# A change to a kernel

A Trainium2 kernel in raw Bass for eight cores. Each change is traced through the code before it is run; then its result is given, and at the end why.

## The inputs

The reference program's inputs, by name, type and shape, before any split over the cores:

~~~text
L0_attn_hidden_states: float32 [4, 2048, 4096]
L0_attn_Wq: float32 [4096, 4096]
L0_attn_Wk: float32 [4096, 1024]
L0_attn_Wv: float32 [4096, 1024]
L0_attn_Wo: float32 [4096, 4096]
L0_ffn_gate_qweight: int32 [4096, 1376]
L0_ffn_gate_scales: float32 [32, 11008]
L0_ffn_gate_qzeros: int32 [32, 1376]
L0_ffn_up_qweight: int32 [4096, 1376]
L0_ffn_up_scales: float32 [32, 11008]
L0_ffn_up_qzeros: int32 [32, 1376]
L0_ffn_down_qweight: int32 [11008, 512]
L0_ffn_down_scales: float32 [86, 4096]
L0_ffn_down_qzeros: int32 [86, 512]
~~~

## The kernel

This version passes the check below. Parts that the changes do not touch are left out, as marked.

~~~python
import numpy as np
from contextlib import ExitStack
import concourse.bass as bass
import concourse.mybir as mybir
from concourse.bass_utils import run_bass_kernel_spmd
F32 = mybir.dt.float32
BF16 = mybir.dt.bfloat16
I32 = mybir.dt.int32
I16 = mybir.dt.int16
ALU = mybir.AluOpType
AF = mybir.ActivationFunctionType
AX = mybir.AxisListType
# ... lines 13 to 22 left out
GROUPS = ([("V", 0, False), ("K", 0, False), ("K", 1, False), ("V", 1, False),
           ("K", 0, True), ("V", 0, True)] + [("Q", c, True) for c in range(4)]
          + [("K", 1, True), ("V", 1, True)] + [("Q", c, True) for c in range(4, 8)])
SLAB_OF = [2, 0, 1, 3, 0, 2, 4, 5, 6, 7, 1, 3, 8, 9, 10, 11]
TILES = ([(g, t) for t0 in (0, 4) for g in (0, 1) for t in range(t0, t0 + 4)]
         + [(g, t) for g in range(2, len(GROUPS)) for t in range(8)])
NT = len(TILES)
RING = 13
TILES += [(g, t) for g in range(len(GROUPS), len(GROUPS) + 8) for t in range(8)]
K_LIST = [i for i in range(NT) if GROUPS[TILES[i][0]][0] == "K"]
V_LIST = [i for i in range(NT) if GROUPS[TILES[i][0]][0] == "V"]
Q_LIST = [i for i in range(NT) if GROUPS[TILES[i][0]][0] == "Q"]
E_LIST = [i for i in range(NT) if GROUPS[TILES[i][0]][0] != "V"]
KT_LIST = [i for i in K_LIST if GROUPS[TILES[i][0]][2] or TILES[i][1] == 7]
KN = {i: n for n, i in enumerate(K_LIST)}
VN = {i: n for n, i in enumerate(V_LIST)}
QN = {i: n for n, i in enumerate(Q_LIST)}
EN = {i: n for n, i in enumerate(E_LIST)}
KTN = {i: n for n, i in enumerate(KT_LIST)}
BN = {i: n + 1 for n, i in enumerate(i for i in range(NT) if i not in QN)}
NB = len(BN)
ST_SLOT = {i: 15 + n if n < 8 else i + 1 for n, i in enumerate(V_LIST[:16])}
NG = len(GROUPS) + 8
NLY = 11
GU = ([(f, h) for h in range(2) for f in range(2)]
# ... lines 48 to 63 left out
HP = [(0, 8), (8, 16), (16, 24), (24, 32), (32, 35), (35, 40), (40, 48), (48, 51), (51, 56), (56, 64),
      (64, 72), (72, 80), (80, 86)]
def ring_use(n):
    return n // RING + (1 if n % RING >= 8 else 0)
# ... lines 68 to 73 left out
def build_program():
    nc = bass.Bass("TRN2", target_bir_lowering=False)
    es = ExitStack()
    def din(name, shape, dty):
        return nc.dram_tensor(name, shape, dty, kind="ExternalInput").ap()
    def dint(name, shape, dty):
        return nc.dram_tensor(name, shape, dty, kind="Internal").ap()
# ... lines 81 to 96 left out
    out = nc.dram_tensor("out", [M, 4096], F32, kind="ExternalOutput").ap()
    e_sp = dint("e_sp", [2, 2, 8, 512], F32)
    o_sp = dint("o_sp", [7, 2, 128, 4, 512], BF16)
# ... lines 100 to 107 left out
    oT = [sb("oT0", [128, 8, 4, 512], BF16, XT), sb("oT1", [128, 8, 4, 512], BF16, XT + 32768)]
# ... lines 109 to 120 left out
    ring = [sb(f"ring{i}", [128, 4, 512], BF16, RG + 4096 * i) for i in range(RING)]
    ly = ([sb(f"ly{i}", [128, 512], F32, R2 + 58368 + 2048 * i) for i in range(3)]
          + [sb(f"ly{i}", [128, 512], F32, WW + 23808 + 2048 * (i - 3)) for i in range(3, 5)]
          + [sb(f"ly{i}", [128, 512], F32, RG + 40960 + 2048 * (i - 5)) for i in range(5, NLY)])
# ... lines 125 to 127 left out
    koT = sb("koT", [128, 4, 1024], BF16, R2)
    skT = sb("skT", [128, 4, 1088], BF16, R2 + 8192)
    vv = sb("vv", [128, 8, 512], BF16, R2 + 16896)
    eG = sb("eG", [128, 8, 512], BF16, R2 + 25088)
    ko = sb("ko", [128, 8, 512], BF16, R2 + 33280)
    qT = [sb(f"qT{i}", [128, 512], BF16, R2 + 41472 + 1024 * i) for i in range(3)]
    sqT = [sb(f"sqT{i}", [128, 512], BF16, R2 + 44544 + 1024 * i) for i in range(2)]
# ... lines 135 to 150 left out
    ident = sb("ident", [128, 128], BF16, WW)
# ... lines 152 to 157 left out
    skTh = sb("skTh", [128, 8, 64], BF16, WW + 3840)
# ... lines 159 to 161 left out
    sqr = [sb(f"sqr{i}", [128, 512], BF16, WW + 11520 + 1024 * i) for i in range(2)]
    qtr = [sb(f"qtr{i}", [128, 512], BF16, WW + 13568 + 1024 * i) for i in range(2)]
# ... lines 164 to 166 left out
    xr = [sb(f"xr{i}", [128, 512], F32, WW + 6912 + 2048 * i) for i in range(2)]
    junk = [sb(f"junk{i}", [128, 512], BF16, WW + 11520 + 1024 * i) for i in range(4)]
    junk2 = [sb(f"junk2{i}", [128, 512], BF16, WW + 19712 + 1024 * i) for i in range(4)]
    Y = [sb(f"Y{i}", [128, 512], F32, WW + 15616 + 2048 * i) for i in range(4)]
# ... lines 171 to 173 left out
    dss = [sb(f"dss{i}", [128, 7, 128], BF16, WW + 19712 + 1792 * i) for i in range(2)]
    X1 = ([sb(f"X1{i}", [128, 512], F32, WW + 15616 + 2048 * i) for i in range(2)]
          + [sb(f"X1{i}", [128, 512], F32, WW + 23808 + 2048 * (i - 2)) for i in range(2, 4)])
    st = sb("st", [128, 2, 8, 8], F32, WW + 27904)
    lnp = [sb(f"lnp{i}", [128, 8, 7], F32, WW + 3072 + 256 * i) for i in range(2)]
# ... lines 179 to 202 stand in the diff
    d_c, d_cb = sem("d_c"), sem("d_cb")
    d_xp = [sem(f"d_xp{i}") for i in range(8)]
    d_xq = [sem(f"d_xq{i}") for i in range(4)]
    d_xm1 = [sem(f"d_xm1{i}") for i in range(8)]
    d_ring = [sem(f"d_ring{i}") for i in range(RING)]
    d_elst, d_el = sem("d_elst"), [sem(f"d_el{i}") for i in range(4)]
    d_ost = [sem("d_ost0"), sem("d_ost1")]
    d_oT = [sem("d_oT0"), sem("d_oT1")]
    d_xr = [sem("d_xr0"), sem("d_xr1")]
    d_yst = [sem(f"d_yst{i}") for i in range(4)]
# ... lines 213 to 219 stand in the diff
    d_out0, d_out1 = sem("d_out0"), sem("d_out1")
    def hb_at(k0, k1):
        b, at = (0, 0) if k0 < 35 else ((1, 35) if k0 < 51 else (2, 51))
        return hb[b][:, k0 - at:k1 - at, :]
    def kind(i):
        return GROUPS[TILES[i][0]][0] if 0 <= i < NT else None
    def main(i):
        return GROUPS[TILES[i][0]][2]
    def col(i):
# ... lines 229 to 234 stand in the diff
            return el[:, 0, kv // 4, kv % 4, 7:8]
        return el[:, 1, kv // 4, kv % 4, tok(i) - 1:tok(i)]
    def pe_program(t):
        def gsum(i):
            t.wait_ge(dv_bank, BN[i])
            if i >= 8:
                t.wait_ge(ac_G, KN[i])
                nq = sum(1 for q in Q_LIST if q < i)
                if nq:
                    t.wait_ge(dv_snm, nq)
            t.matmul(bank(i if i < 8 else 3), Uc[:], ga[i % 2][:], start=True, stop=True).then_inc(pe_G, 1)
        def dense_mm(i, c, b):
            g, tt = TILES[i]
            w_ = ring[(8 * g + c) % RING] if g else first_w[c]
            for j in range(4 * c, 4 * c + 4):
                if i >= NT:
                    x = oT[tt // 4][:, c, tt % 4, (j % 4) * 128:(j % 4 + 1) * 128]
                else:
                    x = (xt if main(i) else xp)[tt // 4][:, j, (tt % 4) * 128:(tt % 4 + 1) * 128]
                mm = t.matmul(bank(b), x, w_[:, j % 4, :], start=(j == 0), stop=(j == 31))
            return mm
        def dense(i):
            g, tt = TILES[i]
# ... lines 258 to 264 stand in the diff
                t.wait_ge(dv_bank, BN[i - 2])
            for c in range(8):
                if tt == 0:
                    n = 8 * g + c
                    t.wait_ge(d_ring[n % RING], 16 * ring_use(n))
                if i == 32:
                    t.wait_ge(d_xp[c], 32)
                elif i == 36:
                    t.wait_ge(d_xm1[c], 32)
                if i in (NT, NT + 4) and c == 0:
                    t.wait_ge(d_oT[tt // 4], 112)
                if NT <= i < NT + 8 and c == 7:
                    t.wait_ge(ac_O, 57 + tt)
                mm = dense_mm(i, c, i % 2)
                if i >= 8 * NG - 4 and c % 2 == 0:
                    row_quarter(4 * (i - 8 * NG + 4) + c // 2)
                if c == 7:
# ... lines 282 to 306 stand in the diff
            t.wait_ge(ac_G, 4)
            t.wait_ge(dv_bank, BN[i])
            if n:
                t.wait_ge(dv_Tp, n)
            v_ = vh[:, n // 8, :] if tt == 7 else vr[n if n < 8 else n % 2][:]
            for h in range(4):
# ... lines 313 to 342 stand in the diff
                              skT[:, col(i) % 4, tt * 128:tt * 128 + 192], start=True, stop=True)
# ... lines 344 to 349 stand in the diff
                mm = t.matmul(ps[:, 5, h * 128:(h + 1) * 128], Pm[n % 2][:, h, 128:256], ident[:],
                              start=False, stop=True, skip_group_check=True)
            mm.then_inc(pe_PB, 1)
            for h in range(4):
                mm = t.matmul(ps[:, 6, h * 64:(h + 1) * 64], Pm[n % 2][:, h, 0:128], ident[:, 0:64],
                              start=True, stop=True)
            if tt < 7:
                if n // 8 * 7 + tt:
                    t.wait_ge(dv_T, n // 8 * 7 + tt)
                mm = t.matmul(ps[:, 4, 384:512], ko[:, tt, kv * 128:(kv + 1) * 128],
                              vv[:, tt, kv * 128:(kv + 1) * 128], start=True, stop=True)
            mm.then_inc(pe_VB, 1)
        def outputs(i):
            n, tt, kv = QN[i], tok(i), col(i) % 4
            t.wait_ge(dv_PT, n + 1)
            t.wait_ge(ac_PTp, n + 1)
            t.matmul(bank(7), vv[:, tt, kv * 128:(kv + 1) * 128], PT[n % 2][:], start=True, stop=True)
            vp = vh[:, col(i) // 4, :] if tt == 0 else vv[:, tt - 1, :]
            t.matmul(bank(7).rearrange("p (h q) -> p h q", h=4)[:, :, 0:64],
                     vp[:, kv * 128:(kv + 1) * 128], PTp[n % 2][:],
                     start=False, stop=True, skip_group_check=True)
            t.matmul(bank(7), Sb[n % 2][:], qT[n % 3][:], start=False, stop=True,
                     skip_group_check=True).then_inc(pe_O, 1)
        def post(i):
            if kind(i - 4) == "Q":
                outputs(i - 4)
            if kind(i - 3) == "Q":
# ... lines 377 to 392 stand in the diff
                t.wait_ge(dv_row, r + 1)
                t.wait_ge(ac_row, r + 1)
            if r:
                t.wait_ge(ac_te if q % 2 else dv_te, (n - 4) // 2 + 1)
            tb = ps[:, 4 + q, :].bitcast(BF16)
            for j in range(8):
                mm = t.transpose(tb[:, j * 128:(j + 1) * 128],
                                 xrow[r % 4][:].rearrange("t a b -> t (a b)")
                                 .rearrange("t (p j) -> t j p", j=32)[:, 8 * q + j, :], ident[:])
            mm.then_inc(pe_x1, 1)
        for c in range(8):
            t.wait_ge(d_xp[c], 16)
            t.wait_ge(d_xm1[c], 16)
            for i in range(8):
                if i == 4:
                    t.wait_ge(d_ring[(8 + c) % RING], 16)
                mm = dense_mm(i, c, i)
                if c == 7:
                    mm.then_inc(pe_dense, 1)
        for c in range(8):
            if c % 2 == 0:
                t.wait_ge(d_xq[c // 2], 16)
            for i in range(8, 12):
                if c == 0:
                    t.wait_ge(dv_bank, BN[i - 8])
                mm = dense_mm(i, c, i - 8)
                if c == 7:
                    mm.then_inc(pe_dense, 1)
            if c % 2 == 1:
                t.wait_ge(d_c, 48)
                gsum(4 + c // 2)
# ... lines 424 to 431 stand in the diff
            b = 2 * ((u + 1) % 4)
            t.wait_ge(dv_ws, f + 1)
            if u < 3:
                t.wait_ge(dv_te, (8, 15, 16)[u])
                t.wait_ge(ac_te, (8, 15, 16)[u])
            elif u == 3:
                t.wait_ge(dv_bank, NB + 64)
            for mat in range(2):
# ... lines 440 to 444 left out
                for kt in range(32):
                    if u == 0 and kt % 4 == 2:
                        row_quarter(16 + 8 * mat + kt // 4)
                    mm = t.matmul(bank(b + mat), ws[f % 4][:, mat * 33 + kt, :], x1T[half][:, kt, :],
                                  start=(kt == 0), stop=(kt == 31))
                mm.then_inc(pe_gu, 1)
        def down_mm(G, tt, c, kt):
            return t.matmul(bank(down_bank(G, tt)), hb_at(kt, kt + 1)[:, 0, tt * 128:(tt + 1) * 128],
                            wd[(11 * G + c) % 4][:, :, kt - CH[c][0], :], start=(kt == 0), stop=(kt == NF - 1))
        for G in range(16):
            for c, (k0, k1) in enumerate(CH):
                q = 11 * G + c
                if G == 15 and c >= 8:
                    continue
                t.wait_ge(d_wd[q % 4], 16 * (q // 4 + 1))
                for kt in range(k0, k1):
# ... lines 461 to 467 stand in the diff
                        elif kt == 0:
                            t.wait_ge(dv_y2, 4 * (G - 2) + tt + 1)
                        mm = down_mm(G, tt, c, kt)
                        if kt == NF - 1:
                            mm.then_inc(pe_dn, 1)
                        elif kt == k1 - 1 and tt == 3:
                            mm.then_inc(pe_wd, 1)
        for tt in range(4):
            for c in range(8, 11):
# ... lines 477 to 479 left out
                for kt in range(*CH[c]):
                    mm = down_mm(15, tt, c, kt)
            mm.then_inc(pe_dn, 1)
    def dve_program(v):
        step = Count()
        def heads(b):
            return bank(b).rearrange("p (h d) -> p h d", h=4)
        def stat_of(what, i):
            return stat[:, what, i % 2, :]
        def negmax(i):
            v.wait_ge(pe_dense, i + 1)
            return v.tensor_reduce(out=stat_of(0, i), in_=heads(bank_of(i)), axis=AX.X, op=ALU.max, negate=True)
        def rope_products(i):
            Ab, Bb = (A_m, B_m) if main(i) else (A_p, B_p)
            tt = tok(i) if main(i) else 8
            src = heads(bank_of(i))
            cs = cos[:, tt, :].unsqueeze(1).broadcast_to([128, 8, 64])
            sn = sin[:, tt, :].unsqueeze(1).broadcast_to([128, 4, 64])
            dst = Bb[:].rearrange("p (h d) -> p h d", h=4)
            v.wait_ge(d_c, 48)
            v.tensor_tensor(out=Ab[:].rearrange("p (e d) -> p e d", e=8),
                            in0=bank(bank_of(i)).rearrange("p (e d) -> p e d", e=8), in1=cs, op=ALU.mult)
            v.scalar_tensor_tensor(out=dst[:, :, 0:64], in0=src[:, :, 64:128], scalar=-1.0, in1=sn,
                                   op0=ALU.mult, op1=ALU.mult)
            return v.tensor_tensor(out=dst[:, :, 64:128], in0=src[:, :, 0:64], in1=sn, op=ALU.mult)
        def rope_sum(i):
            Ab, Bb = (A_m, B_m) if main(i) else (A_p, B_p)
            return v.tensor_tensor(out=sqr[i % 2][:], in0=Ab[:], in1=Bb[:], op=ALU.add)
        def k_front(i):
            if i not in KTN:
                negmax(i).then_inc(dv_nm, 1)
                return
            negmax(i)
            if KTN[i]:
                v.wait_ge(dv_sk, KTN[i])
            rope_products(i).then_inc(dv_nm, 1)
        def k_gate(i):
# ... lines 517 to 523 stand in the diff
            v.scalar_tensor_tensor(out=ga[i % 2][:], in0=bank(bank_of(i)), scalar=0.0, in1=ga[i % 2][:],
                                   op0=ALU.min, op1=ALU.subtract).then_inc(dv_bank, 1)
        def k_norm(i):
            n = KN[i]
            v.wait_ge(ac_e, EN[i] + 1)
            v.reciprocal(out=stat_of(2, i), in_=stat_of(1, i)).then_inc(dv_step, 1)
# ... lines 530 to 532 left out
            dst = ko if main(i) else ko_p
            if 8 <= n < 16:
                v.wait_ge(pe_D, n - 7)
            for h in range(4):
                s = slice(h * 128, (h + 1) * 128)
                ins = v.scalar_tensor_tensor(out=dst[:, tok(i), s], in0=ek[i % 2][:, s],
# ... lines 539 to 558 stand in the diff
        def v_evac(i):
            n, tt = VN[i], tok(i)
            v.wait_ge(pe_dense, i + 1)
            if main(i):
                if n == 24:
                    v.wait_ge(pe_O, 32)
                dst = vv[:, tt, :]
            elif tt == 7:
                dst = vh[:, n // 8, :]
            else:
                if n >= 8:
                    v.wait_ge(pe_D, n - 1)
                dst = vr[n if n < 8 else n % 2][:]
            v.tensor_scalar(out=dst, in0=bank(bank_of(i)), scalar1=0.5, scalar2=0.0,
                            op0=ALU.mult, op1=ALU.add).then_inc(dv_bank, 1)
        def pre_state(i):
            n, tt, kc = VN[i], tok(i), VN[i] // 8
            v.wait_ge(pe_D, n + 1)
            if tt == 0:
                v.tensor_copy(out=Ts[:, kc * 4:kc * 4 + 4, :], in_=heads(6)).then_inc(dv_Tp, 1)
                return
            v.wait_ge(d_el[kc], 16 * tt)
            v.wait_ge(dv_Tp, n)
            for h in range(4):
                ins = v.scalar_tensor_tensor(out=Ts[:, kc * 4 + h, :], in0=Ts[:, kc * 4 + h, :],
                                             scalar=el[:, 0, kc, h, tt - 1:tt],
                                             in1=ps[:, 6, h * 128:(h + 1) * 128],
                                             op0=ALU.mult, op1=ALU.add)
            ins.then_inc(dv_Tp, 1)
        def s_mask(i):
            n = QN[i]
            mk = maskF if tok(i) == 0 else maskN
            v.wait_ge(pe_S, n + 1)
            if n:
                v.wait_ge(ac_se, n)
            for b in range(2):
                ins = v.scalar_tensor_tensor(
                    out=sws[:, 2 * b:2 * b + 2, :].rearrange("p h c -> p (h c)"),
                    in0=ps[:, 3 + b, 0:384], scalar=SCALE, in1=mk[:], op0=ALU.mult, op1=ALU.add)
            ins.then_inc(dv_step, 1)
            return step.next()
        def s_negmax(i, at):
            v.wait_ge(dv_step, at)
            v.tensor_reduce(out=stat_of(3, i), in_=sws[:], axis=AX.X, op=ALU.max,
                            negate=True).then_inc(dv_snm, 1)
        def s_norm(i):
            n = QN[i]
            v.wait_ge(ac_se, n + 1)
# ... lines 607 to 613 left out
        def pt_mask(i):
            n = QN[i]
            v.wait_ge(pe_PB, n + 1)
            if n >= 2:
                v.wait_ge(pe_O, n - 1)
            v.tensor_tensor(out=PT[n % 2][:].rearrange("p (h q) -> p h q", h=4), in0=heads(5),
                            in1=cmask[:].unsqueeze(1).broadcast_to([128, 4, 128]),
                            op=ALU.mult).then_inc(dv_PT, 1)
# ... lines 622 to 628 stand in the diff
            n = QN[i]
            kv = col(i) % 4
            v.wait_ge(ac_e, EN[i] + 1)
# ... lines 632 to 637 stand in the diff
                                             scalar=stat[:, 2, i % 2, h:h + 1],
                                             in1=eG[:, tok(i), kv * 128:(kv + 1) * 128],
                                             op0=ALU.mult, op1=ALU.mult)
            ins.then_inc(dv_q, 1)
        def state(i):
            n = QN[i]
            kv = col(i)
            v.wait_ge(pe_VB, n + 1)
            v.wait_ge(ac_Sb, n + 1)
            if tok(i):
                v.wait_ge(dv_T, n // 8 * 7 + tok(i))
            v.wait_ge(d_el[kv // 4], 128)
            v.wait_ge(d_el[2 + kv // 4], 128)
            v.scalar_tensor_tensor(out=Ts[:, kv, :], in0=Ts[:, kv, :], scalar=el_before(i),
                                   in1=ps[:, 4, 384:512], op0=ALU.mult, op1=ALU.add).then_inc(dv_T, 1)
        def q_slot(i):
            at = None
            if kind(i - 2) == "Q":
                at = s_mask(i - 2)
            if kind(i) == "Q":
                negmax(i)
            if at is not None:
                s_negmax(i - 2, at)
            if kind(i) == "Q":
                if QN[i]:
                    v.wait_ge(dv_sq, QN[i])
                rope_products(i).then_inc(dv_nm, 1)
            if kind(i - 3) == "Q":
                pt_mask(i - 3)
            if at is not None:
                s_norm(i - 2)
            if kind(i) == "Q":
                q_sum(i)
                q_norm(i)
            if kind(i - 3) == "Q" and tok(i - 3) < 7:
# ... lines 673 to 691 left out
        for i in range(12, NT):
            if kind(i) == "V":
                v_evac(i)
            if kind(i) == "K":
                k_front(i)
            q_slot(i)
            if kind(i - 1) == "K" and i > 12:
# ... lines 699 to 706 stand in the diff
            if i == 34:
                v.wait_ge(d_cb, 64)
                halo(0)
                for b in range(2):
                    ins = v.memset(Pm[b][:, :, 0:64], 0.0)
            if i == 84:
                halo(1)
        def dq(f, p):
# ... lines 715 to 731 left out
            elif p < 6:
# ... lines 733 to 758 left out
        def row_pieces(r):
# ... lines 760 to 762 left out
            for g in (0, 2, 4, 5, 6):
                n = 7 * r + g
                v.wait_ge(d_ly[n % NLY], 16 * (n // NLY + 1))
                ins = v.tensor_scalar(out=xrow[r % 4][:, 4 * g:4 * g + 4, :].rearrange("p a b -> p (a b)"),
                                      in0=ly[n % NLY][:], scalar1=lnp[0][:, r, 2:3],
                                      scalar2=lnp[0][:, r, 4:5], op0=ALU.add, op1=ALU.mult)
            ins.then_inc(dv_row, 1)
        def row_evac(r):
            for q in (0, 2):
                v.wait_ge(pe_x1, 4 * r + q + 1)
                v.tensor_copy(out=x1T[r // 4][:, 8 * q:8 * q + 8, r % 4 * 128:(r % 4 + 1) * 128],
                              in_=ps[:, 4 + q, :].bitcast(BF16).rearrange("p (j t) -> p j t", j=8)
# ... lines 775 to 778 left out
        for w in range(64):
            i = NT + w
            if w < 4:
                q_slot(i)
            v.wait_ge(pe_dense, i + 1)
            v.wait_ge(d_xr[w % 2], 16 * (w // 2 + 1))
            if w >= 4:
                v.wait_ge(d_yst[w % 4], 16 * (w // 4))
# ... lines 787 to 793 stand in the diff
                v.wait_ge(ac_O, 64)
                v.wait_ge(d_ost[0], 16 * 28)
                v.wait_ge(d_ost[1], 16 * 28)
            if 8 <= w < 28:
                dq((w - 8) // 10, (w - 8) % 10)
# ... lines 799 to 805 left out
        def h_mult(u):
# ... lines 807 to 810 left out
            v.tensor_tensor(out=hst[u % 4][:], in0=bank(2 * ((u + 1) % 4) + 1), in1=SG[u % 2][:],
# ... lines 812 to 844 left out
        for f in range(2, NF):
            h_mult(UO[f, 0])
            if down_tile_at(f) is not None:
# ... lines 848 to 861 left out
        for z in range(64):
            G, tt = z // 4, z % 4
# ... lines 864 to 867 left out
            v.tensor_tensor(out=yrow[tt][:, 512 * (G % 8):512 * (G % 8) + 512], in0=bank(down_bank(G, tt)),
                            in1=X1[tt][:], op=ALU.add).then_inc(dv_y2, 1)
            if G == 15:
                row_var(1, 4 + tt, dv_st2, ac_sq2)
                out_rows(4 + tt)
            elif z == 31:
# ... lines 874 to 876 left out
    def act_program(a):
        step = Count()
        def exps(i):
            a.wait_ge(dv_nm, EN[i] + 1)
            for h in range(4):
                s = slice(h * 128, (h + 1) * 128)
                ins = a.activation(out=ek[i % 2][:, s], in_=ps[:, bank_of(i), s], func=AF.Exp,
# ... lines 884 to 886 left out
        def k_front(i):
            exps(i)
            g = ga[i % 2]
            if KN[i] >= 2:
                a.wait_ge(dv_ko, KN[i] - 1)
            a.activation(out=g[:], in_=bank(bank_of(i)), func=AF.Abs).then_inc(ac_step, 1)
# ... lines 893 to 896 left out
        def k_decay(i):
            n = KN[i]
            G = bank(i if i < 8 else 3)
            a.wait_ge(pe_G, n + 1)
            a.activation(out=ga[i % 2][:], in_=G, func=AF.Exp, scale=-1.0).then_inc(ac_enG, 1)
            if main(i):
                a.activation(out=eG[:, tok(i), :], in_=G, func=AF.Exp)
            row = el_m if main(i) else el_p
            if n:
                a.wait_ge(d_elst, 16 * n)
            a.activation(out=row[96:128, :], in_=ps[96:128, i if i < 8 else 3, :],
                         func=AF.Exp).then_inc(ac_G, 1)
        def o_evac(i):
            n, tt = QN[i], tok(i)
            a.wait_ge(pe_O, n + 1)
            if n < 56:
                if n >= 2:
                    a.wait_ge(d_ost[n % 2], 16 * (n // 2))
                dst = ost[n % 2][:]
            else:
                if tt >= 4:
# ... lines 918 to 932 stand in the diff
            if n >= 2:
                a.wait_ge(pe_VB, n - 1)
            for h in range(4):
                ins = a.activation(out=Pm[n % 2][:, h, 64:256], in_=sws[:, h, :], func=AF.Exp,
                                   bias=stat[:, 3, i % 2, h:h + 1], scale=1.0,
                                   accum_out=stat[:, 4, i % 2, h:h + 1])
            ins.then_inc(ac_se, 1)
        def prev_evac(i):
            n = QN[i]
            a.wait_ge(pe_VB, n + 1)
            if n >= 2:
                a.wait_ge(pe_O, n - 1)
            a.activation(out=PTp[n % 2][:], in_=ps[:, 6, 0:256].rearrange("p (h q) -> p h q", h=4),
                         func=AF.Copy).then_inc(ac_PTp, 1)
        def state_bf(i):
            n, kv = QN[i], col(i)
            if n >= 2:
                a.wait_ge(pe_O, n - 1)
            a.wait_ge(d_el[kv // 4], 128)
            a.wait_ge(d_el[2 + kv // 4], 128)
            a.wait_ge(dv_Tp, 16)
            if tok(i):
                a.wait_ge(dv_T, n // 8 * 7 + tok(i))
            a.activation(out=Sb[n % 2][:], in_=Ts[:, kv, :], func=AF.Identity,
                         scale=el_before(i)).then_inc(ac_Sb, 1)
# ... lines 958 to 965 stand in the diff
                exps(i)
            if kind(i - 3) == "Q":
# ... lines 968 to 973 stand in the diff
        k_front(6)
        k_decay(5)
        k_front(7)
        k_decay(6)
        k_decay(7)
        for i in range(12, NT):
            if kind(i - 1) == "K" and i > 12:
                k_decay(i - 1)
            if kind(i) == "K":
                k_front(i)
            q_slot(i)
        def sums(src, junk, k, r, g, done):
            if k >= 2:
                a.wait_ge(done, k - 1)
            a.activation(out=junk[k % 2][:], in_=src, func=AF.Identity, scale=1.0 / HID,
                         accum_out=st[:, 0, r, g:g + 1])
            a.activation(out=junk[2 + k % 2][:], in_=src, func=AF.Square, scale=1.0 / 64,
# ... lines 991 to 1001 left out
        def row_pieces(r):
# ... lines 1003 to 1005 left out
            for g in (1, 3, 7):
                n = 7 * r + g
                if g < 7:
                    a.wait_ge(d_ly[n % NLY], 16 * (n // NLY + 1))
                ins = a.activation(out=xrow[r % 4][:, 4 * g:4 * g + 4, :].rearrange("p a b -> p (a b)"),
                                   in_=Y[r % 4][:] if g == 7 else ly[n % NLY][:], func=AF.Identity,
                                   scale=lnp[0][:, r, 4:5], bias=lnp[0][:, r, 5:6])
            ins.then_inc(ac_row, 1)
        def row_evac(r):
            for q in (1, 3):
                a.wait_ge(pe_x1, 4 * r + q + 1)
                a.activation(out=x1T[r // 4][:, 8 * q:8 * q + 8, r % 4 * 128:(r % 4 + 1) * 128],
                             in_=ps[:, 4 + q, :].bitcast(BF16).rearrange("p (j t) -> p j t", j=8),
                             func=AF.Copy).then_inc(ac_te, 1)
        for w in range(64):
            if w < 4:
                q_slot(NT + w)
            a.wait_ge(dv_bank, NB + w + 1)
            sums(Y[w % 4][:], junk, w, w % 8, w // 8, ac_sq)
# ... lines 1025 to 1033 left out
        for u in range(len(GU)):
# ... lines 1035 to 1037 left out
            a.activation(out=SG[u % 2][:], in_=bank(2 * ((u + 1) % 4)), func=AF.Silu).then_inc(ac_sg, 1)
        def residual(z):
            G, tt = z // 4, z % 4
            r = 4 * (G // 8) + tt
            a.wait_ge(d_x1[tt], 16 * (G + 1))
# ... lines 1043 to 1053 left out
        for z in range(64):
            G, tt = z // 4, z % 4
            a.wait_ge(dv_y2, z + 1)
            sums(yrow[tt][:, 512 * (G % 8):512 * (G % 8) + 512], junk2, z, 4 * (G // 8) + tt, G % 8, ac_sq2)
            if G < 15:
                residual(z + 4)
            if G == 15:
                out_rows(4 + tt)
            elif z == 31:
                for r in range(4):
                    out_rows(r)
    def pool_program(g):
        def w_chunk(n):
            c = n % 8
            if n >= 8 + RING:
                g.wait_ge(pe_w if (n - RING) % 8 < 7 else pe_dense, w_freed(n - RING))
            g.dma_start(out=ring[n % RING][:] if n >= 8 else first_w[c][:],
                        in_=(wqkv[SLAB_OF[n // 8]] if n < NT else wo_t[n // 8 - 16])[:, 4 * c:4 * c + 4, :]
                        ).then_inc(d_ring[n % RING] if n >= 8 else d_xm1[c], 16)
        def w_freed(n):
            return (n // 8 - 1) * 7 + n % 8 + 1 if n % 8 < 7 else n // 8 * 8 + 8
        def m_chunk(half, c):
            g.dma_start(out=xt[half][:, 4 * c:4 * c + 4, :],
                        in_=x_main[half][:, 4 * c:4 * c + 4, :]).then_inc(d_xm1[c] if half else d_xp[c], 16)
# ... lines 1078 to 1085 left out
        for dst, src in ((ident, c_ident), (cmask, c_cmask), (maskN, c_maskN), (maskF, c_maskF)):
            g.dma_start(out=dst[:], in_=src).then_inc(d_cb, 16)
        for n in range(16, 8 * NG):
            w_chunk(n)
            if n == 20:
                g.wait_ge(pe_dense, 12)
                for c in range(4):
                    m_chunk(0, c)
            elif n == 25:
                for c in range(4, 8):
                    m_chunk(0, c)
            elif n == 34:
                g.wait_ge(pe_D, 8)
                for c in range(4):
                    m_chunk(1, c)
            elif n == 44:
                g.wait_ge(dv_Tp, 16)
# ... lines 1103 to 1117 left out
        for z in range(64):
            G, tt = z // 4, z % 4
            if G:
                g.wait_ge(dv_y2, z - 3)
            g.dma_start(out=X1[tt][:], in_=y_sp[4 * (G // 8) + tt][:, 512 * (G % 8):512 * (G % 8) + 512]
# ... lines 1123 to 1132 left out
    def sp_program(y):
        def xr_load(w):
            if w >= 2:
                y.wait_ge(dv_bank, NB + w - 1)
            y.dma_start(out=xr[w % 2][:], in_=x_res[w // 8][w % 8]).then_inc(d_xr[w % 2], 16)
        for dst, src in ((Uc, c_U), (cos, c_cos), (sin, c_sin)):
            y.dma_start(out=dst[:], in_=src).then_inc(d_c, 16)
        for i in range(NT + 4):
            if kind(i - 1) == "K":
                k = i - 1
                n = KN[k]
                row = el_m if main(k) else el_p
                y.wait_ge(ac_G, n + 1)
                y.dma_start(out=e_sp[n // 16][n // 8 % 2][tok(k):tok(k) + 1, :],
# ... lines 1147 to 1150 left out
                with nc.allow_non_contiguous_dma(reason="a column of decays for each head"):
                    y.dma_start(out=el[:, n // 16, n // 8 % 2, :, tok(k):tok(k) + 1],
                                in_=e_sp[n // 16][n // 8 % 2][tok(k):tok(k) + 1, :]
                                .rearrange("t (h d) -> d h t", h=4)).then_inc(d_el[n // 8], 16)
            if kind(i - 4) == "Q":
                q = QN[i - 4]
                if q < 56:
# ... lines 1158 to 1174 stand in the diff
            y.dma_start(out=pk[f % 2][:], in_=pk_t[f]).then_inc(d_pk[f % 2], 16)
            if f >= 2:
                y.wait_ge(dv_ws, f - 1)
            y.dma_start(out=ss[f % 2][:], in_=ss_t[f]).then_inc(d_ss[f % 2], 16)
        def ly_load(n):
            r, g = n // 7, n % 7
            if n >= NLY:
                m = n - NLY
# ... lines 1183 to 1185 left out
            y.dma_start(out=ly[n % NLY][:], in_=y_sp[r][:, 512 * g:512 * g + 512]).then_inc(d_ly[n % NLY], 16)
        for w in range(64):
            y.wait_ge(dv_bank, NB + w + 1)
            y.dma_start(out=y_sp[w % 8][:, 512 * (w // 8):512 * (w // 8) + 512],
                        in_=Y[w % 4][:]).then_inc(d_yst[w % 4], 16)
            if w + 2 < 64:
                xr_load(w + 2)
            if w == 5:
                y.wait_ge(pe_O, 64)
# ... lines 1195 to 1197 left out
            elif w == 52:
# ... lines 1199 to 1201 left out
            elif w == 55:
                y.wait_ge(pe_dense, 8 * NG - 8)
                for n in range(5, NLY):
                    ly_load(n)
            elif w >= 56:
                for n in range(NLY + 7 * (w - 56), min(56, NLY + 7 * (w - 55))):
# ... lines 1208 to 1213 left out
        def h_store(u):
            f, half = GU[u]
            y.wait_ge(dv_h, u + 1)
            y.dma_start(out=h_sp[half][:, f, :], in_=hst[u % 4][:]).then_inc(d_hst[u % 4], 16)
# ... lines 1218 to 1221 left out
        def hb_load(half, n):
            k0, k1 = HP[n]
            y.dma_start(out=hb_at(k0, k1), in_=h_sp[half][:, k0:k1, :]).then_inc(d_hb[n], 16)
# ... lines 1225 to 1228 left out
        def wd_load(q):
            G, (k0, k1) = q // 11, CH[q % 11]
# ... lines 1231 to 1236 left out
            y.dma_start(out=wd[q % 4][:, :, 0:k1 - k0, :],
                        in_=wd_sp[4 * (G % 8):4 * (G % 8) + 4, :, k0:k1, :].rearrange("k p t n -> p k t n")
# ... lines 1239 to 1245 left out
        for f in range(2, NF):
            h_store(UO[f, 0])
            k = down_tile_at(f)
            if k is not None:
# ... lines 1250 to 1261 left out
            elif f == 83:
# ... lines 1263 to 1267 left out
            elif f == 84:
# ... lines 1269 to 1274 left out
        for n in range(8, len(HP) - 1):
            hb_load(0, n)
        h_stored(len(GU) - 1)
        hb_load(0, len(HP) - 1)
        y.wait_ge(dv_h, len(GU))
        for q in range(3, 11 * 16):
            wd_load(q)
            if 81 <= q < 92:
                for n, (k0, k1) in enumerate(HP):
# ... lines 1284 to 1306 left out
def _weights(inputs):
# ... lines 1308 to 1345 left out
    ident = np.eye(128, dtype=np.float32)
# ... lines 1347 to 1354 left out
    shared = dict(wqkv=wqkv, wo_t=wo_t, pk_t=pk_t, ss_t=ss_t, dpk_t=dpk_t, dss_t=dss_t,
                  c_ident=ident, c_U=(tri / GN).astype(np.float32), c_cmask=tri,
# ... lines 1357 to 1387 left out
~~~

## The check

Each version is built for the chip and then run in the instruction-level simulator with its race detector on. The run must end, and the outputs must be finite and agree with the reference within bounds. A version can fail by a data race, a semaphore race, a deadlock, NaN or inf, wrong values, a read of memory that it has not written, or a refusal by the build. The simulator fills memory that was never written with NaN and refuses most reads of bytes that still belong to an earlier tile.

## Change 1, to the kernel above

~~~diff
--- before.py
+++ after.py
@@ -179,24 +179,29 @@
     ps = es.enter_context(nc.psum_tensor("ps", [128, 8, 512], F32))
     def bank(i):
         return ps[:, i, :]
-    TBb = ps[:, 2, :].bitcast(BF16)
     def down_bank(G, tt):
         return (4 * (G % 2) + 2 + tt) % 8
+    def in_block(i):
+        return NT + 8 <= i < 8 * NG - 8
     def bank_of(i):
-        return i if i < 8 else (i - 8 if i < 12 else i % 2)
+        if i < 12:
+            return i % 8
+        return 4 * (i // 4 % 2) + i % 4 if in_block(i) else i % 2
     def sem(name):
         return es.enter_context(nc.semaphore(name))
-    pe_dense, pe_w, pe_G, pe_KT, pe_D = (sem(n) for n in ("pe_dense", "pe_w", "pe_G", "pe_KT", "pe_D"))
-    pe_T, pe_S, pe_PB, pe_VB, pe_O = (sem(n) for n in ("pe_T", "pe_S", "pe_PB", "pe_VB", "pe_O"))
+    pe_dense, pe_w, pe_G, pe_D = (sem(n) for n in ("pe_dense", "pe_w", "pe_G", "pe_D"))
+    pe_S, pe_PB, pe_VB, pe_O = (sem(n) for n in ("pe_S", "pe_PB", "pe_VB", "pe_O"))
     pe_x1, pe_gu, pe_dn, pe_wd = (sem(n) for n in ("pe_x1", "pe_gu", "pe_dn", "pe_wd"))
     dv_step, dv_bank, dv_nm, dv_ko, dv_sk = (sem(n) for n in ("dv_step", "dv_bank", "dv_nm", "dv_ko", "dv_sk"))
-    dv_skT, dv_halo, dv_Tp, dv_T, dv_snm = (sem(n) for n in ("dv_skT", "dv_halo", "dv_Tp", "dv_T", "dv_snm"))
+    dv_halo, dv_Tp, dv_T, dv_snm = (sem(n) for n in ("dv_halo", "dv_Tp", "dv_T", "dv_snm"))
+    d_sk, d_ko = [sem("d_sk0"), sem("d_sk1")], [sem("d_ko0"), sem("d_ko1")]
+    d_sqT, d_qT = [sem("d_sqT0"), sem("d_sqT1")], [sem(f"d_qT{i}") for i in range(3)]
     dv_sq, dv_q, dv_PT, dv_P = (sem(n) for n in ("dv_sq", "dv_q", "dv_PT", "dv_P"))
     dv_eps, dv_st, dv_row, dv_te = sem("dv_eps"), sem("dv_st"), sem("dv_row"), sem("dv_te")
     dv_pk, dv_ws, dv_h = (sem(n) for n in ("dv_pk", "dv_ws", "dv_h"))
     dv_dpk, dv_wd, dv_y2, dv_st2, dv_out = (sem(n) for n in ("dv_dpk", "dv_wd", "dv_y2", "dv_st2", "dv_out"))
     ac_step, ac_e, ac_l, ac_enG, ac_G = (sem(n) for n in ("ac_step", "ac_e", "ac_l", "ac_enG", "ac_G"))
-    ac_se, ac_qT, ac_PTp, ac_Sb = (sem(n) for n in ("ac_se", "ac_qT", "ac_PTp", "ac_Sb"))
+    ac_se, ac_PTp, ac_Sb = (sem(n) for n in ("ac_se", "ac_PTp", "ac_Sb"))
     ac_O, ac_sq, ac_row, ac_te, ac_sg, ac_x1, ac_sq2, ac_out = (
         sem(n) for n in ("ac_O", "ac_sq", "ac_row", "ac_te", "ac_sg", "ac_x1", "ac_sq2", "ac_out"))
     ac_st, ac_st2 = sem("ac_st"), sem("ac_st2")
@@ -213,7 +218,8 @@
     d_ly = [sem(f"d_ly{i}") for i in range(NLY)]
     d_pk, d_ss = [sem("d_pk0"), sem("d_pk1")], [sem("d_ss0"), sem("d_ss1")]
     d_hst = [sem(f"d_hst{i}") for i in range(4)]
-    d_hb = [sem(f"d_hb{i}") for i in range(len(HP))]
+    d_hb = d_ly + [sem(f"d_hb{i}") for i in range(NLY, len(HP))]
+    HB0 = [16 * len(range(n, 56, NLY)) if n < NLY else 0 for n in range(len(HP))]
     d_dpk, d_dss = [sem("d_dpk0"), sem("d_dpk1")], [sem("d_dss0"), sem("d_dss1")]
     d_x1 = [sem(f"d_x1{i}") for i in range(4)]
     d_wst, d_wd = sem("d_wst"), [sem(f"d_wd{i}") for i in range(4)]
@@ -229,6 +235,8 @@
         return GROUPS[TILES[i][0]][1]
     def tok(i):
         return TILES[i][1]
+    def keys_to(i, tiles):
+        return 16 * sum(1 for k in tiles if k <= i and k % 2 == i % 2)
     def el_before(i):
         kv = col(i)
         if tok(i) == 0:
@@ -258,7 +266,7 @@
             if i < 14:
                 t.wait_ge(dv_bank, BN[i - 4])
             elif i >= NT + 2:
-                t.wait_ge(dv_bank, NB + i - NT - 1)
+                t.wait_ge(dv_bank, NB + i - NT - (1 if i >= 8 * NG - 6 or i < NT + 8 else 7))
             elif kind(i - 2) == "Q":
                 t.wait_ge(ac_e, EN[i - 2] + 1)
             else:
@@ -282,25 +290,6 @@
                     mm.then_inc(pe_dense, 1)
                 elif tt == 7:
                     mm.then_inc(pe_w, 1)
-        def key_transposes(i):
-            n = KTN[i]
-            src = ko if main(i) else None
-            t.wait_ge(d_cb, 64)
-            t.wait_ge(dv_sk, n + 1)
-            if n:
-                t.wait_ge(dv_skT, n)
-            if main(i):
-                t.wait_ge(dv_ko, KN[i] + 1)
-                nq = sum(1 for q in Q_LIST if q < i)
-                if nq:
-                    t.wait_ge(ac_qT, nq)
-            for h in range(4):
-                mm = t.transpose(TBb[:, 512 + h * 128:512 + (h + 1) * 128],
-                                 sqr[i % 2][:, h * 128:(h + 1) * 128], ident[:])
-                if src is not None:
-                    mm = t.transpose(TBb[:, h * 128:(h + 1) * 128],
-                                     src[:, tok(i), h * 128:(h + 1) * 128], ident[:])
-            mm.then_inc(pe_KT, 1)
         def state_sum(i):
             n, tt = VN[i], tok(i)
             t.wait_ge(dv_ko, n + 1)
@@ -313,30 +302,19 @@
                 mm = t.matmul(ps[:, 6, h * 128:(h + 1) * 128], ko_p[:, tt, h * 128:(h + 1) * 128],
                               v_[:, h * 128:(h + 1) * 128], start=True, stop=True)
             mm.then_inc(pe_D, 1)
-        def q_transposes(i):
-            n = QN[i]
-            if n % 32 == 0:
-                t.wait_ge(dv_skT, 2 + 8 * (col(i) // 4 + 1))
-                if n:
-                    t.wait_ge(ac_qT, n)
-            t.wait_ge(dv_q, n + 1)
-            for h in range(4):
-                mm = t.transpose(TBb[:, 512 + h * 128:512 + (h + 1) * 128],
-                                 sqr[i % 2][:, h * 128:(h + 1) * 128], ident[:])
-            for h in range(4):
-                mm = t.transpose(TBb[:, h * 128:(h + 1) * 128],
-                                 qtr[i % 2][:, h * 128:(h + 1) * 128], ident[:])
-            mm.then_inc(pe_T, 1)
         def scores(i):
             n, tt = QN[i], tok(i)
             if n % 32 == 0:
                 t.wait_ge(dv_halo, col(i) // 4 + 1)
+                for k in K_LIST[16 + 8 * (n // 32) + 6:][:2]:
+                    t.wait_ge(d_sk[k % 2], keys_to(k, KT_LIST))
+                    t.wait_ge(d_ko[k % 2], keys_to(k, KT_LIST[2:]))
                 t.wait_ge(ac_G, 16 + 8 * (col(i) // 4 + 1))
                 if n:
                     t.wait_ge(dv_snm, n)
             if n and tt < 2:
                 t.wait_ge(dv_T, n // 8 * 7)
-            t.wait_ge(ac_qT, n + 1)
+            t.wait_ge(d_sqT[n % 2], 16 * (n // 2 + 1))
             for h in range(4):
                 mm = t.matmul(ps[:, 3 + h // 2, (h % 2) * 192:(h % 2 + 1) * 192],
                               sqT[n % 2][:, h * 128:(h + 1) * 128],
@@ -344,6 +322,7 @@
             mm.then_inc(pe_S, 1)
         def weights_T(i):
             n, tt, kv = QN[i], tok(i), col(i) % 4
+            t.wait_ge(d_qT[n % 3], 16 * (n // 3 + 1))
             t.matmul(bank(5), koT[:, kv, tt * 128:(tt + 1) * 128], qT[n % 3][:], start=True, stop=True)
             t.wait_ge(dv_P, n + 1)
             for h in range(4):
@@ -377,16 +356,11 @@
                 weights_T(i - 3)
             if kind(i - 2) == "Q":
                 scores(i - 2)
-            for k in KT_LIST:
-                if k + 2 == i:
-                    key_transposes(k)
             for k in V_LIST[:16]:
                 if ST_SLOT[k] == i:
                     state_sum(k)
             if kind(i - 1) == "K" and i > 12:
                 gsum(i - 1)
-            if kind(i - 1) == "Q":
-                q_transposes(i - 1)
         def row_quarter(n):
             r, q = n // 4, n % 4
             if q == 0:
@@ -424,8 +398,27 @@
         for i in range(12, NT):
             dense(i)
             post(i)
+        def wo_block(i0):
+            for i in range(i0, i0 + 4):
+                if i >= NT + 16:
+                    t.wait_ge(dv_bank, NB + i - NT - 7)
+                elif i % 4 < 2 and i < NT + 12:
+                    t.wait_ge(dv_bank, NB + 7 + i % 4)
+            for c in range(8):
+                if i0 % 8 == 0:
+                    n = i0 + c
+                    t.wait_ge(d_ring[n % RING], 16 * ring_use(n))
+                for i in range(i0, i0 + 4):
+                    mm = dense_mm(i, c, bank_of(i))
+                    if c == 7:
+                        mm.then_inc(pe_dense, 1)
+                    elif i % 8 == 7:
+                        mm.then_inc(pe_w, 1)
         for i in range(NT, 8 * NG):
-            dense(i)
+            if not in_block(i):
+                dense(i)
+            elif i % 4 == 0:
+                wo_block(i)
             if i < NT + 4:
                 post(i)
         for u, (f, half) in enumerate(GU):
@@ -461,7 +454,7 @@
                     if G % 8 == 0:
                         for n, piece in enumerate(HP):
                             if piece[0] == kt:
-                                t.wait_ge(d_hb[n], 16 * (G // 8 + 1))
+                                t.wait_ge(d_hb[n], HB0[n] + 16 * (G // 8 + 1))
                     for tt in range(4):
                         if kt == 0 and G < 2:
                             t.wait_ge(dv_h, 169 + 2 * G + tt // 2)
@@ -517,7 +510,9 @@
             if i in KTN:
                 n = KTN[i]
                 if n >= 2:
-                    v.wait_ge(pe_KT, n - 1)
+                    v.wait_ge(d_sk[i % 2], keys_to(i, KT_LIST) - 16)
+                if KN[i] in (24, 25):
+                    v.wait_ge(d_sqT[i % 2], 16 * 16)
                 v.wait_ge(dv_nm, EN[i] + 1)
                 rope_sum(i).then_inc(dv_sk, 1)
             v.wait_ge(ac_l, KN[i] + 1)
@@ -539,20 +534,9 @@
                                              scalar=stat[:, 2, i % 2, h:h + 1], in1=ga[i % 2][:, s],
                                              op0=ALU.mult, op1=ALU.mult)
             ins.then_inc(dv_ko, 1)
-        def k_evac(i):
-            n = KTN[i]
-            v.wait_ge(pe_KT, n + 1)
-            dec = TBb[:, 0:512].rearrange("p (h t) -> p h t", h=4)
-            rot = TBb[:, 512:1024].rearrange("p (h t) -> p h t", h=4)
-            if main(i):
-                v.tensor_copy(out=koT[:, :, tok(i) * 128:(tok(i) + 1) * 128], in_=dec)
-                v.tensor_copy(out=skT[:, :, 64 + tok(i) * 128:64 + (tok(i) + 1) * 128],
-                              in_=rot).then_inc(dv_skT, 1)
-            else:
-                kc = col(i)
-                v.tensor_copy(out=skTh[:, kc * 4:kc * 4 + 4, :], in_=rot[:, :, 64:128]).then_inc(dv_skT, 1)
         def halo(kc):
-            v.wait_ge(dv_skT, 2)
+            for k in KT_LIST[:2]:
+                v.wait_ge(d_sk[k % 2], keys_to(k, KT_LIST))
             if kc:
                 v.wait_ge(pe_S, 32)
             v.tensor_copy(out=skT[:, :, 0:64], in_=skTh[:, kc * 4:kc * 4 + 4, :]).then_inc(dv_halo, 1)
@@ -622,7 +606,9 @@
         def q_sum(i):
             n = QN[i]
             if n >= 2:
-                v.wait_ge(pe_T, n - 1)
+                v.wait_ge(d_sqT[n % 2], 16 * (n // 2))
+            if n % 32 < 2:
+                v.wait_ge(d_sk[i % 2], keys_to(i, KT_LIST))
             v.wait_ge(dv_nm, EN[i] + 1)
             rope_sum(i).then_inc(dv_sq, 1)
         def q_norm(i):
@@ -632,6 +618,8 @@
             v.reciprocal(out=stat_of(2, i), in_=stat_of(1, i)).then_inc(dv_step, 1)
             v.wait_ge(dv_step, step.next())
             v.wait_ge(ac_G, 16 + 8 * (col(i) // 4 + 1))
+            if n >= 2:
+                v.wait_ge(d_qT[(n - 2) % 3], 16 * ((n - 2) // 3 + 1))
             for h in range(4):
                 s = slice(h * 128, (h + 1) * 128)
                 ins = v.scalar_tensor_tensor(out=qtr[i % 2][:, s], in0=ek[i % 2][:, s],
@@ -699,8 +687,6 @@
                 k_norm(i - 1)
             if kind(i) == "K":
                 k_gate(i)
-            if i - 2 in KTN:
-                k_evac(i - 2)
             for k in V_LIST[:16]:
                 if ST_SLOT[k] == i:
                     pre_state(k)
@@ -787,7 +773,7 @@
                 v.wait_ge(ac_sq, w - 3)
             if w >= 60:
                 v.wait_ge(ac_row, w - 59)
-            v.tensor_tensor(out=Y[w % 4][:], in0=bank(i % 2), in1=xr[w % 2][:],
+            v.tensor_tensor(out=Y[w % 4][:], in0=bank(bank_of(i)), in1=xr[w % 2][:],
                             op=ALU.add).then_inc(dv_bank, 1)
             if w == 5:
                 v.wait_ge(pe_O, 64)
@@ -918,15 +904,6 @@
                     a.wait_ge(pe_dense, NT)
                 dst = oT[tt // 4][:, 7, tt % 4, :]
             a.activation(out=dst, in_=bank(7), func=AF.Copy).then_inc(ac_O, 1)
-        def q_evac(i):
-            n = QN[i]
-            a.wait_ge(pe_T, n + 1)
-            if n >= 2:
-                a.wait_ge(pe_S, n - 1)
-            a.activation(out=sqT[n % 2][:], in_=TBb[:, 512:1024], func=AF.Copy)
-            if n >= 3:
-                a.wait_ge(pe_O, n - 2)
-            a.activation(out=qT[n % 3][:], in_=TBb[:, 0:512], func=AF.Copy).then_inc(ac_qT, 1)
         def s_exps(i):
             n = QN[i]
             a.wait_ge(dv_snm, n + 1)
@@ -958,8 +935,6 @@
         def q_slot(i):
             if kind(i - 4) == "Q":
                 o_evac(i - 4)
-            if kind(i - 1) == "Q":
-                q_evac(i - 1)
             if kind(i - 2) == "Q":
                 s_exps(i - 2)
             if kind(i) == "Q":
@@ -968,6 +943,13 @@
                 prev_evac(i - 3)
             if kind(i - 2) == "Q":
                 state_bf(i - 2)
+            if i in (125, 129):
+                half = (i - 125) // 4
+                a.wait_ge(pe_dense, i - 1)
+                a.wait_ge(d_ost[0], 16 * 28)
+                a.wait_ge(d_ost[1], 16 * 28)
+                for kv in range(7):
+                    a.dma_start(out=oT[half][:, kv, :, :], in_=o_sp[kv][half]).then_inc(d_oT[half], 16)
         k_front(4)
         k_front(5)
         k_decay(4)
@@ -1158,17 +1140,33 @@
                     y.wait_ge(ac_O, q + 1)
                     y.dma_start(out=o_sp[q // 8][q % 8 // 4][:, q % 4, :],
                                 in_=ost[q % 2][:]).then_inc(d_ost[q % 2], 16)
-            if i in (124, 128):
-                half = (i - 124) // 4
-                if half:
-                    y.wait_ge(dv_sq, 64)
-                    xr_load(0)
-                    xr_load(1)
-                y.wait_ge(pe_dense, i)
-                y.wait_ge(d_ost[0], 16 * 28)
-                y.wait_ge(d_ost[1], 16 * 28)
-                for kv in range(7):
-                    y.dma_start(out=oT[half][:, kv, :, :], in_=o_sp[kv][half]).then_inc(d_oT[half], 16)
+            if i in KTN:
+                y.wait_ge(dv_sk, KTN[i] + 1)
+                if main(i):
+                    dst = skT[:, :, 64 + tok(i) * 128:64 + (tok(i) + 1) * 128]
+                    if KN[i] == 24:
+                        y.wait_ge(pe_S, 32)
+                        y.wait_ge(pe_PB, 32)
+                    y.dma_start_transpose(out=dst, in_=sqr[i % 2][:]).then_inc(d_sk[i % 2], 16)
+                else:
+                    y.dma_start_transpose(out=skTh[:, col(i) * 4:col(i) * 4 + 4, :],
+                                          in_=sqr[i % 2][64:128, :]).then_inc(d_sk[i % 2], 16)
+            if kind(i) == "Q":
+                n = QN[i]
+                y.wait_ge(dv_sq, n + 1)
+                if n >= 2:
+                    y.wait_ge(pe_S, n - 1)
+                y.dma_start_transpose(out=sqT[n % 2][:].rearrange("p (h t) -> p h t", h=4),
+                                      in_=sqr[i % 2][:]).then_inc(d_sqT[n % 2], 16)
+                y.wait_ge(dv_q, n + 1)
+                if n >= 3:
+                    y.wait_ge(pe_O, n - 2)
+                y.dma_start_transpose(out=qT[n % 3][:].rearrange("p (h t) -> p h t", h=4),
+                                      in_=qtr[i % 2][:]).then_inc(d_qT[n % 3], 16)
+            if i == NT:
+                y.wait_ge(dv_sq, 64)
+                xr_load(0)
+                xr_load(1)
         def pk_load(f):
             if f >= 2:
                 y.wait_ge(dv_pk, f - 1)
~~~

### Trace

1. Hunks in order.
- PSUM/semaphores: drops `TBb` (bank 2), adds `in_block`, widens `bank_of`; removes `pe_KT`, `pe_T`, `dv_skT`, `ac_qT`; adds `d_sk`, `d_ko`, `d_sqT`, `d_qT`.
- `d_hb` shares the `d_ly` semaphores, with offsets `HB0`.
- Helper `keys_to` is added.
- PE: dense wait altered; `key_transposes` and `q_transposes` removed; `scores` and `weights_T` get DMA waits; `wo_block` added; down loop uses `HB0`.
- DVE: `k_gate`, `q_sum`, `q_norm` wait on DMA semaphores; `k_evac` removed; `halo` altered; Y reads `bank(bank_of(i))`.
- ACT: `q_evac` removed; the oT loads move here at slots 125 and 129.
- SP: oT loads removed; transposes of `sqr` and `qtr` added; xr loads at `i == NT`.

2. Tile numbers. V group 0 takes i = 0..3 and 8..11, K group 1 takes 4..7 and 12..15, then K 16..23, V 24..31, main K 32..39, main V 40..47, Q 48..79, K 80..87, V 88..95, Q 96..127; NT = 128. KT_LIST is 15, 23, 32..39, 80..87. K_LIST[16] is 32, so K_LIST[22] and [23] are 38 and 39.

3. Halo keys. SP at i = 15 waits `dv_sk` >= 1 and transposes `sqr[1][64:128, :]` into `skTh`, with `d_sk[1]` += 16; at 23 the same, reaching 32. The DVE `halo(0)` at slot 34 waits for 16 and 32 on `d_sk[1]`. The source has 64 partitions and is two-byte, the destination is SBUF, and the issuer is SP. The Trainium skill's DMA page asks for HWDGE, an SBUF destination, a two-byte dtype and a partition count that is a multiple of 16; all hold. `skTh` starts at WW + 3840, a multiple of 32 past WW.

4. Is `sqr` overwritten while a transpose reads it? `k_gate` for n >= 2 waits `d_sk[i % 2]` >= `keys_to(i, KT_LIST) - 16`. At i = 32 that is 0, with no earlier even transpose. At 33 it is 32, covering 15 and 23. At 39 it is 80, covering 15, 23, 33, 35, 37. For i = 23 (n = 1) there is no d_sk wait: does its `rope_sum` overwrite `sqr[1]` while transpose 15 reads? The printed `k_front` waits only `dv_sk`, 1, which is the writer's own count. SP at i = 16..22 handles decay rows, and the DVE passes `pre_state` only with `d_el[kc]` counts for V tiles. The ordering before slot 23 needs examination.

5. `rope_sum(23)` against DMA 15. Program order on SP gives issue, not completion; the skill's DMA page states that completion is not FIFO per issuing engine. So no printed line proves the transpose at 15 finished before the write at 23. Eight tiles of 32 matmuls each lie between them, so in time it has long ended, but a detector working from semaphore order could name it. In detail, `n >= 2` was right for the old `pe_KT` because two parities were assumed, yet 15 and 23 share parity 1. This is a possible race, provided the detector judges by ordering and not by overlap in time.

6. Is there an indirect order? The old code with `n >= 2` had the same shape: `v.wait_ge(pe_KT, n - 1)` gave nothing for 23, but `k_evac(15)` at DVE slot 17 waited `pe_KT` >= 1, so the DVE knew. `k_evac` is removed, and with it that wait. DVE slots 17..22 print `k_norm`, `k_gate`, `v_evac` and `pre_state`; none names `d_sk`. In the printed lines the gap stands.

7. Query sqr and qtr. `q_sum` at 48 and 49 waits `d_sk[0]` >= 64 (32, 34, 36, 38) and `d_sk[1]` >= 96 (15, 23, 33, 35, 37, 39). Those transposes are all issued by SP before 48, so the waits are met. For n = 2, `d_sqT[0]` >= 16 and `d_qT[0]` >= 16 hold the rewrite of `sqr[0]` and `qtr[0]`. SP at 48 waits `dv_sq` >= 1 and `dv_q` >= 1, both produced by `q_slot(48)`, and increments `d_sqT[0]`, `d_qT[0]`.

8. Which increments does `scores` need? At n = 0 (post(50), i = 48) it waits `d_sk[0]` >= 64 and `d_sk[1]` >= 96, and also `t.wait_ge(d_ko[k % 2], keys_to(k, KT_LIST[2:]))`. KT_LIST[2:] is the main keys. For k = 38 the even ones up to 38 are 32, 34, 36, 38: value 64. For k = 39: 64 on `d_ko[1]`.

9. Who increments `d_ko`? The name is created in this change, so unmarked lines cannot carry it. In the added lines it appears at its definition and in this wait. The SP hunk for main(i) issues one transpose, `in_=sqr[i % 2][:]` into `skT` with `d_sk`. No added line reads `ko` into `koT`. The old producer of `koT`, `v.tensor_copy(out=koT...` in `k_evac`, is deleted. Hunk offsets around SP agree (-18 before 1158), so no extra SP insertion exists in between. Both semaphores stay at 0.

10. Consequence. PE stops at the wait for `d_ko[0]` >= 64 in `scores(48)`. `pe_S` never reaches 1, so DVE `s_mask(48)` in slot 50 waits `pe_S` >= 1 and stops; ACT waits `dv_snm` >= 1 in `s_exps`; SP reaches n = 2 at i = 50 and waits `pe_S` >= 1 or the DVE. Nothing else feeds `d_ko`. The unwritten `koT` would be read by `weights_T`, but PE does not arrive there.

11. Remaining places, briefly. `wo_block` at 136 fills banks 0..3, with waits NB + 7 and NB + 8 for banks 0 and 1; 140 fills banks 4..7; all lie past the stop. `HB0` counts the 56 ly loads: n = 0 gives 16·6, consistent with `range(n, 56, 11)`. The PE's dropped `d_cb` wait before `ident` is covered by `dv_halo`, since the DVE waits `d_cb` >= 64 at slot 34. The oT loads on ACT come after the stop.

12. Weighing. The `d_ko` wait has no increment anywhere, on every schedule. The step-5 race is earlier in time but rests on the detector flagging accesses far apart. The missing transposes of `ko` make a hang the certain outcome, so the forecast is a deadlock in the first `scores`, with a reported race on `sqr[1]` as the lesser chance.

Verdict before the run: it deadlocks (chance of passing: 2 in 100).

### Result

The version deadlocked.

~~~text
DeadlockException: Deadlock detected!
simulate(): machine quiescent with 5 timeline(s) still parked — deadlock:
  Core 0: PE is stuck at I-2156 (EventSemaphore, just after kernel.py:262): d_ko0 (Sem123) is 0 and must be >= 64. Nothing found on this core adds to it.
  Core 0: SP is stuck at I-37083 (EventSemaphore, just before kernel.py:1159): dv_sq (Sem130) is 2 and must be >= 3. DVE I-26649 (TensorTensor, kernel.py:500) would add 1, but comes 21 instructions after I-26628, where DVE is stuck; 61 more instructions would add to it.
  Core 0: DVE is stuck at I-26628 (EventSemaphore, just before kernel.py:579): pe_S (Sem104) is 0 and must be >= 1. PE I-2164 (Matmult, kernel.py:319) would add 1, but comes 8 instructions after I-2156, where PE is stuck; 63 more instructions would add to it.
  Core 0: PL is stuck at I-36441 (EventSemaphore, just before kernel.py:1052): pe_w (Sem101) is 35 and must be >= 36. PE I-2388 (Matmult, kernel.py:262) would add 1, but comes 232 instructions after I-2156, where PE is stuck; 125 more instructions would add to it.
  Core 0: ACT is stuck at I-33356 (EventSemaphore, just before kernel.py:913): dv_snm (Sem120) is 0 and must be >= 1. DVE I-26634 (TensorReduce, kernel.py:586) would add 1, but comes 6 instructions after I-26628, where DVE is stuck; 63 more instructions would add to it.
~~~

## Trying a fix

Steps 8 to 10 found it: `d_ko0` is 0, must reach 64. Repair: SP transposes each main `ko` tile into `koT` after `dv_ko`. Same incomplete replacement: tile 23 lacks a completion wait (step 5), and ACT's `junk[2]`, `junk[3]` overwrite `qtr` before the last `d_qT` counts.

~~~diff
--- before.py
+++ after.py
@@ -510,5 +510,5 @@
             if i in KTN:
                 n = KTN[i]
-                if n >= 2:
+                if n:
                     v.wait_ge(d_sk[i % 2], keys_to(i, KT_LIST) - 16)
                 if KN[i] in (24, 25):
@@ -1003,4 +1003,6 @@
             if w < 4:
                 q_slot(NT + w)
+            if w < 2:
+                a.wait_ge(d_qT[(62 + w) % 3], 16 * ((62 + w) // 3 + 1))
             a.wait_ge(dv_bank, NB + w + 1)
             sums(Y[w % 4][:], junk, w, w % 8, w // 8, ac_sq)
@@ -1141,4 +1143,9 @@
                     y.dma_start(out=o_sp[q // 8][q % 8 // 4][:, q % 4, :],
                                 in_=ost[q % 2][:]).then_inc(d_ost[q % 2], 16)
+            if i - 1 in KTN and main(i - 1):
+                k = i - 1
+                y.wait_ge(dv_ko, KN[k] + 1)
+                y.dma_start_transpose(out=koT[:, :, tok(k) * 128:(tok(k) + 1) * 128],
+                                      in_=ko[:, tok(k), :]).then_inc(d_ko[k % 2], 16)
             if i in KTN:
                 y.wait_ge(dv_sk, KTN[i] + 1)
~~~

Four main tiles of each parity give both `d_ko` semaphores 64, then 128. SP waits for `dv_ko` one slot late, and `k_norm` precedes the `k_gate` that needs SP, so no cycle forms. At tile 80 the existing `pe_S` and `pe_PB` waits protect `koT`. The final `d_qT` totals are 336 and 352. The main risk is another missing order in the later reuse of banks, scratch space or the shared `d_hb` semaphores, which the deadlock hid. Chance of passing: 74 in 100.

The patched version passed the check.

The run confirms that the added `ko` transposes end the deadlock with outputs inside the bounds; the patched version was not run on a chip. The patch cures the fault and gives up no part of the change. The waits at tile 23 and before `sums` were never tested alone, so neither is proven necessary. "ACT's `junk[2]`, `junk[3]` overwrite `qtr` before the last `d_qT` counts" says too much: no run reported a race.

## Why change 1 failed

A wait for a count needs increments that add up to it; this follows from the code and the message. The Trainium skill's page on debugging hangs lists unsatisfiable semaphore waits as a cause, so a chip would hang too.

Before the change, `key_transposes` moved `ko` as well as `sqr` and raised `pe_KT`, and `k_evac` wrote both `koT` and `skT` before it raised `dv_skT`. Deleting the new wait instead would only expose the unwritten `koT`.

The trace in hindsight. Steps 8 and 9, on which the verdict rests, hold. Details in steps 4 and 6 are false. Step 4 says that `k_front` waits only `dv_sk`, while its `negmax` also waits `pe_dense` and its `rope_products` waits `d_c`. Step 6 says that none of the calls it lists names `d_sk`, while `k_gate` does, under `if i in KTN`, which no tile from 16 to 22 meets; and `v_evac` has no V tile in those slots. Step 9 decided it by finding `d_ko` only at its definition and its wait; the message's "Nothing found on this core adds to it" confirms that. Step 10 left SP's wait as "`pe_S` >= 1 or the DVE"; the message settles it as `dv_sq` >= 3.

Steps 5 and 6 raised a second doubt: `rope_sum(23)` rewriting `sqr[1]` with no printed wait on transpose 15. The patched version adds that wait, but the failing run reported no race although it had got past tile 23. The doubt is therefore neither confirmed nor settled for the chip. Step 5's remark that "two parities were assumed" is a guess.

To carry over. When PE transposes and their evacuations are replaced by DMA transposes, list every buffer that the removed code wrote, and for each new semaphore find the increment that reaches each wait's value.
